# A change to a kernel

A Trainium2 kernel in raw Bass. Each change is traced through the code before it is run; then its result is given, and at the end why.

## The inputs

From the reference program:

~~~python
kernel_name = 'mk_sandwich_d1_jaxref_r8_6006b4'
~~~

The reference program's inputs, by name, type and shape:

~~~text
L0_attn_x: float32 [8, 256, 128]
L0_attn_qkv_w: float32 [384, 128]
L0_attn_out_w: float32 [128, 128]
L0_attn_hex_w: float32 [6, 128]
L0_attn_hamming_lambda_logit: float32 []
L0_attn_q6_w: float32 [6, 128]
L0_attn_transforms: float32 [7, 6, 6]
L0_attn_transform_weights: float32 [16, 7]
L0_attn_scale_logit: float32 []
L0_attn_sips_alpha: float32 [1]
L0_attn_sips_beta: float32 [1]
L0_ffn_Wqkv: float32 [6, 128, 3072]
L0_ffn_q_scale: float32 [6, 64]
L0_ffn_k_scale: float32 [6, 64]
L0_ffn_Wo: float32 [6, 1024, 128]
L0_ffn_ln_g: float32 [6, 128]
L0_ffn_ln_b: float32 [6, 128]
L0_ffn_W1: float32 [6, 128, 682]
L0_ffn_b1: float32 [6, 682]
L0_ffn_W2: float32 [6, 341, 128]
L0_ffn_b2: float32 [6, 128]
~~~

## The kernel

This version passes the check below. Parts that the changes do not touch are left out, as marked.

~~~python
from contextlib import ExitStack
import numpy as np
import concourse.bass as bass
from concourse import mybir
F32 = mybir.dt.float32
F32R = mybir.dt.float32r
BF16 = mybir.dt.bfloat16
I32 = mybir.dt.int32
ALU = mybir.AluOpType
ACT = mybir.ActivationFunctionType
AX = mybir.AxisListType
P = 128
B, T, D = 8, 256, 128
NT = B * T // P
TT = T // P
GH = 16
GD = D // GH
GC = GH // 4
NTR, NB = 7, 6
# ... lines 20 to 26 left out
DIN = D * 4 * 2 // 3
# ... lines 28 to 33 left out
UW = 512
UH = UW // HD
UNITS = tuple((i, j) for half in range(2) for j in (half, 2 + half) for i in range(TT))
NUN = len(UNITS)
RING = 4
NV = 2 * TT
NO = 4
# ... lines 41 to 44 left out
EPS = 1e-5
# ... lines 46 to 51 left out
class Steps:
    def __init__(self, eng, s):
        self.eng, self.s, self.before, self.here = eng, s, 0, 0
    def body(self, before):
        self.before, self.here = before, 0
    def then_wait(self, ins, apart=None):
        self.here += 1
        ins.then_inc(self.s, 1)
        if apart is None:
            self.eng.wait_ge(self.s, self.before + self.here)
        else:
            wait_apart(self.eng, apart, self.s, self.before + self.here)
# ... lines 64 to 67 left out
def rsqrt(nc, step, v, t, y, ready=None):
    step.then_wait(nc.vector.tensor_scalar(y.bitcast(I32), v.bitcast(I32), -0.5, float(RSQRT_MAGIC), ALU.mult, ALU.add))
    step.then_wait(nc.vector.tensor_tensor(t, v, y, ALU.mult))
    step.then_wait(nc.vector.tensor_tensor(t, t, y, ALU.mult))
    step.then_wait(nc.vector.tensor_scalar(t, t, -1.0, RSQRT_SCALE, ALU.add, ALU.mult))
    for k, term in enumerate(RSQRT_TERMS):
        step.then_wait(nc.vector.scalar_tensor_tensor(v, v if k else t, term, t, ALU.add, ALU.mult))
    last = nc.vector.scalar_tensor_tensor(y, v, 1.0, y, ALU.add, ALU.mult)
    if ready is None:
        step.then_wait(last)
    else:
        last.then_inc(ready, 1)
def token_norm(nc, dve, step, src, dst, stat, squared, squares_wanted, squares_ready, k):
    s, m, v, t, y = (stat[:, i, :] for i in range(5))
    step.then_wait(nc.vector.tensor_reduce(s, src, AX.X, ALU.add))
    step.then_wait(nc.vector.tensor_scalar(m, s, 1.0 / D, None, ALU.mult))
    nc.vector.tensor_tensor(dst, src, m.unsqueeze(2).to_broadcast([P, NT, D]), ALU.subtract).then_inc(squares_wanted, 1)
    dve.wait_ge(squares_ready, k)
    step.then_wait(nc.vector.tensor_reduce(s, squared, AX.X, ALU.add))
    step.then_wait(nc.vector.tensor_scalar(v, s, 1.0 / D, EPS, ALU.mult, ALU.add))
    rsqrt(nc, step, v, t, y)
    return y.unsqueeze(2).to_broadcast([P, NT, D])
def build_global(nc, x1, X, idf, idb, stage, x, g_qk, g_v, g_bits, g_out, g_tr, g_trw, g_scal, bit_eye, g_low, g_mask,
                 ident, w_qkv, w_loaded, scratch, inverses):
    ctx = ExitStack()
    with ctx:
        def sb(name, shape, dt=F32):
            return ctx.enter_context(nc.sbuf_tensor("g_" + name, shape, dt))
        def sem(name):
            return ctx.enter_context(nc.semaphore("g_" + name))
        xnT = sb("xnT", [P, NT, P])
        xh = sb("xh", [P, 2, 2 * T], F32R)
        xl = sb("xl", [P, 2, 2 * T], F32R)
        y = sb("y", [P, NT, D])
        stat = sb("stat", [P, 5, NT])
# ... lines 103 to 106 left out
        wv = sb("wv", [P, D])
        wout = sb("wout", [P, D])
# ... lines 109 to 114 left out
        val = sb("val", [P, 2, 2 * TT, GH, 32])
# ... lines 116 to 118 left out
        nmx = sb("nmx", [P, NQ, 4, TT])
# ... lines 120 to 132 left out
        rawb = ctx.enter_context(nc.psum_tensor("g_rawb", [P, 2, 512], F32))
# ... lines 134 to 137 left out
        x_loaded, id_loaded, w_in = sem("x_loaded"), sem("id_loaded"), sem("weights_loaded")
        dev_ready, squared, normed, step_s = sem("dev_ready"), sem("squared"), sem("normed"), sem("vector_step")
        xt_ready, xt_copied, cleared, w_split = sem("xT_ready"), sem("xT_copied"), sem("cleared"), sem("weights_split")
        half_tanh, tw_shifted, tw_exp, tw_ready = sem("half_tanh"), sem("tw_shifted"), sem("tw_exp"), sem("tw_ready")
        twT_ready, twT_copied, mixed, mix_ready, scal_ready = sem("twT_ready"), sem("twT_copied"), sem("mixed"), sem("mix_ready"), sem("scal_ready")
        mix_full, mix_high, pool_step = sem("mix_full"), sem("mix_high"), sem("pool_step")
        xs_ready, aux_ready, aux_high, aux_free = sem("xs_ready"), sem("aux_ready"), sem("aux_high"), sem("aux_free")
        bits_tanh, bits_high, bits_ready = sem("bits_tanh"), sem("bits_high"), sem("bits_ready")
        raw_ready, raw_tanh, scaled, add_ready, scored, exped = (
            sem("raw_ready"), sem("raw_tanh"), sem("scaled"), sem("addend_ready"), sem("scored"), sem("exped"))
        pT_ready, pT_copied, o_ready, o_copied = sem("pT_ready"), sem("pT_copied"), sem("o_ready"), sem("o_copied")
        o_stored, o_back, on_ready = sem("o_stored"), sem("o_back"), sem("on_ready")
        sums_back, sums_inverse, r_stored = sem("sums_back"), sem("sums_inverse"), sem("inverses_stored")
        LOADS, OUT_LAG = 11, 10
        thf, prf, pTf = (t[:].rearrange("p s h k -> p (s h k)") for t in (th, pr, pT))
        xin, squares = (f[:, 0:NT * D].rearrange("p (n d) -> p n d", d=D) for f in (thf, prf))
# ... lines 154 to 157 left out
        four = (rawb[:, 0, :], rawb[:, 1, :], addb[:, 0, :], addb[:, 1, :])
# ... lines 159 to 165 left out
        for p in range(NP):
            rest = projections(p + 1) if p + 1 < NP else []
            for Q in range(8 * p, 8 * p + 8):
                for at in "CAB":
                    if at == "C" and Q % 4 == 2 and Q >= OUT_LAG:
                        step_here = ("out", (Q - OUT_LAG) // 4, 0)
                    elif rest and (Q, at) != (8 * p, "B"):
# ... lines 173 to 175 left out
                    place[Q, at] = len(order)
# ... lines 177 to 189 left out
        def _(sp):
            sp.dma_start(x1[:], x.rearrange("(n p) d -> p n d", p=P)).then_inc(x_loaded, 16)
            sp.dma_start(idf[:], ident).then_inc(id_loaded, 16)
# ... lines 193 to 216 left out
        def _(pool):
            step = Steps(pool, pool_step)
            nc.gpsimd.memset(X[:, :, 0:1], 0.0)
            nc.gpsimd.memset(yf[0:KB, 0:2 * GC * P], 0.0).then_inc(cleared, 1)
            step.then_wait(nc.gpsimd.memset(val[:], 0.0))
# ... lines 222 to 224 left out
            nc.gpsimd.tensor_copy(idb[:], idf[:])
            nc.gpsimd.tensor_copy(wbits_h[:], wbits_in)
            step.then_wait(nc.gpsimd.tensor_copy(wqk_h[:], wqk_in))
            nc.gpsimd.tensor_tensor(wbits_l[:], wbits_in, wbits_h[:].bitcast(F32), ALU.subtract)
            nc.gpsimd.tensor_tensor(wqk_l[:], wqk_in, wqk_h[:].bitcast(F32), ALU.subtract).then_inc(w_split, 1)
            def split_x(p):
# ... lines 231 to 234 left out
                step.then_wait(nc.gpsimd.tensor_copy(xh[:, p % 2, :], src))
# ... lines 236 to 239 left out
            def normalize(b):
# ... lines 241 to 243 left out
                nc.gpsimd.tensor_tensor(on[:], oc[:], oden[:], ALU.mult).then_inc(on_ready, 1)
# ... lines 245 to 258 left out
        def _(act):
            def square(k):
                act.wait_ge(dev_ready, k)
                nc.scalar.activation(squares, xin, ACT.Square).then_inc(squared, 1)
            def aux_step(at):
                if at not in place:
                    return
                project(place[at])
# ... lines 267 to 276 left out
            def tanh(Q, t):
                act.wait_ge(raw_ready, 2 * Q + t + 1)
                nc.scalar.activation(th[:, Q % 2, :, columns(t)], rawb[:].rearrange(by_head, i=2)[:, :, 0:P + P * t], ACT.Tanh,
# ... lines 280 to 296 left out
            nc.scalar.activation(tw[:, 16:16 + NTR], tw[:, 8:8 + NTR], ACT.Exp, scale=1.0 / TEMP,
                                 accum_out=tw[:, 24:25]).then_inc(tw_exp, 1)
            for i in range(NT // 4):
                act.wait_ge(xt_ready, i + 1)
# ... lines 301 to 320 left out
            for i in range(NT // 4):
                act.wait_ge(xt_ready, NT // 4 + i + 1)
                nc.scalar.activation(X[:, 2 * i:2 * i + 2, 1:1 + T], four[i].rearrange("p (b t) -> p b t", b=2), ACT.Copy).then_inc(xt_copied, 1)
        @block.vector
        def _(dve):
            step = Steps(dve, step_s)
            dve.wait_ge(x_loaded, 16)
            r = token_norm(nc, dve, step, x1[:], xin, stat, squares, dev_ready, squared, 1)
            nc.vector.tensor_tensor(xin, xin, r, ALU.mult).then_inc(normed, 1)
            dve.wait_ge(w_in, 16 * (LOADS - 1))
            step.then_wait(nc.vector.tensor_reduce(tw[:, 25:26], tw[:, 0:NTR], AX.X, ALU.max))
            nc.vector.tensor_scalar(tw[:, 8:8 + NTR], tw[:, 0:NTR], tw[:, 25:26], None, ALU.subtract).then_inc(tw_shifted, 1)
            dve.wait_ge(half_tanh, 1)
            nc.vector.tensor_scalar(scal[:, 4:5], scal[:, 4:5], -0.25, -0.25, ALU.mult, ALU.add)
            nc.vector.tensor_scalar(scal[:, 5:6], scal[:, 5:6], -1.0 / NB, -1.0 / NB, ALU.mult, ALU.add)
            nc.vector.tensor_scalar(scal[:, 7:8], scal[:, 2:3], -1.0, None, ALU.mult)
            nc.vector.reciprocal(scal[:, 6:7], scal[:, 3:4]).then_inc(scal_ready, 1)
            dve.wait_ge(tw_exp, 1)
            step.then_wait(nc.vector.reciprocal(tw[:, 26:27], tw[:, 24:25]))
            nc.vector.tensor_scalar(tw[:, 32:32 + NTR], tw[:, 16:16 + NTR], tw[:, 26:27], None, ALU.mult).then_inc(tw_ready, 1)
# ... lines 341 to 345 left out
            for copy in range(3):
                at = 2 * NB * copy + NB
                last = nc.vector.tensor_scalar(mix_in.rearrange("p (h e) -> p h e", h=GH)[:, :, at:at + NB],
                                               ob[0:KB, 0:NB * GH].rearrange("p (e h) -> p h e", e=NB),
                                               scal[0:KB, 5:6], None, ALU.mult)
            step.then_wait(last)
            for e in range(2 * GC):
                last = nc.vector.scalar_tensor_tensor(mix_in[:, P * e:P * e + P], eye[:], scal[0:KB, 4:5],
                                                      mix_in[:, P * e:P * e + P], ALU.mult, ALU.add)
# ... lines 355 to 357 left out
            nc.vector.scalar_tensor_tensor(mix[:], mix_hi.bitcast(F32), low_rows[0:KB, 2:3], mix_in, ALU.mult, ALU.add).then_inc(mix_ready, 1)
            def aux_step(at):
                if at not in place:
                    return
                project(place[at])
            def project(k):
                kind, p, c = order[k]
                if kind == "bits":
# ... lines 366 to 368 left out
                    last = nc.vector.scalar_tensor_tensor(bits_s[:, p % 2, :], high[:, k % 3, :].bitcast(F32), low_rows[:, 3:4], bits[:],
                                                          ALU.mult, ALU.add)
# ... lines 371 to 373 left out
                elif kind == "val":
# ... lines 375 to 378 left out
                    nc.vector.tensor_copy(val[:, p % 2, :, :, 0:GD], aux_bank(k).rearrange("p (t h d) -> p t h d", t=2 * TT, h=GH)).then_inc(aux_free, 1)
                elif kind == "out":
                    dve.wait_ge(aux_ready, k + 1)
                    nc.vector.tensor_copy(y[:, TT * p:TT * p + TT, :], aux[:, 0:T].rearrange("p (t d) -> p t d", t=TT)).then_inc(aux_free, 1)
                else:
# ... lines 384 to 387 left out
                    nc.vector.scalar_tensor_tensor(dst[:, p % 2, c, :], high[:, k % 3, :].bitcast(F32), low_rows[:, low:low + 1], aux_bank(k),
                                                   ALU.mult, ALU.add).then_inc(aux_free, 1)
            def factor(Q, t):
                dve.wait_ge(raw_tanh, 2 * Q + t + 1)
                if t:
                    beside = th[:, Q % 2, :, P:2 * P]
                    nc.vector.tensor_scalar(beside, beside, scal[:, 7:8], None, ALU.mult)
                diagonal = th[:, Q % 2, :, 2 * P * t:2 * P * t + P]
                nc.vector.scalar_tensor_tensor(diagonal, diagonal, scal[:, 7:8], mask[:].unsqueeze(1).to_broadcast([P, 4, P]),
                                               ALU.mult, ALU.add).then_inc(scaled, 1)
            def score(Q, t):
                dve.wait_ge(scaled, 2 * Q + t + 1)
                dve.wait_ge(add_ready, 2 * Q + t + 1)
                for h in range(4):
                    s = th[:, Q % 2, h, columns(t)]
                    nc.vector.tensor_tensor_reduce(s, s, addb[:, h // 2, T * (h % 2):T * (h % 2) + P + P * t], 1.0, 3e38, ALU.add, ALU.min,
# ... lines 404 to 433 left out
            r = token_norm(nc, dve, step, y[:], xin, stat, squares, dev_ready, squared, 2)
            step.then_wait(nc.vector.tensor_tensor(xin, xin, r, ALU.mult))
            step.then_wait(nc.vector.tensor_tensor(x1[:], x1[:], xin, ALU.add))
            r = token_norm(nc, dve, step, x1[:], xin, stat, squares, dev_ready, squared, 3)
            nc.vector.tensor_tensor(xin, xin, r, ALU.mult).then_inc(normed, 1)
        @block.tensor
        def _(pe):
            mm = nc.tensor.matmul
            def to_features():
                for i in range(NT // 4):
                    for q in range(4):
                        last = nc.tensor.transpose(four[i][:, P * q:P * q + P], xin[:, 4 * i + q, :], idf[:])
                    last.then_inc(xt_ready, 1)
            def aux_step(at):
                if at not in place:
                    return
                k = place[at]
                pe.wait_ge(aux_free, k)
                project(k)
            def project(k):
                kind, p, c = order[k]
                bank, s = aux_bank(k), p % 2
                if kind == "bits" or kind == "qk":
                    pe.wait_ge(xs_ready, p + 1)
                    w_hi, w_lo = (wbits_h[:], wbits_l[:]) if kind == "bits" else (wqk_h[:, c, :], wqk_l[:, c, :])
                    mm(bank, w_hi, xh[:, s, :], start=True, stop=False)
                    mm(bank, w_hi, xl[:, s, :], start=False, stop=False)
                    last = mm(bank, w_lo, xh[:, s, :], start=False, stop=True)
                elif kind == "left":
                    pe.wait_ge(bits_ready, p + 1)
                    last = mm(bank, mix[:, P * c:P * c + P], bits_s[0:KB, s, :], start=True, stop=True)
                elif kind == "val":
                    for t in range(2 * TT):
                        last = mm(bank[:, D * t:D * t + D], xnT[:, 4 * p + t, :], wv[:], start=True, stop=True)
                else:
                    pe.wait_ge(on_ready, p + 1)
                    for t in range(TT):
                        last = mm(bank[:, D * t:D * t + D], on[:, P * t:P * t + P], wout[:], start=True, stop=True)
                last.then_inc(aux_ready, 1)
            def raw(Q, t):
                U, p, s, q, at = 2 * Q + t, Q // 8, Q // 8 % 2, Q % 4, T * (Q // 4 % 2)
# ... lines 475 to 478 left out
                for h in (0, 2, 1, 3):
                    c, r0 = 2 * (q // 2) + h % 2, 64 * (q % 2) + 32 * (h // 2)
                    rows = slice(r0, r0 + 32)
                    last = mm(rawb[:, h // 2, T * (h % 2):T * (h % 2) + T], qk[rows, s, c, at + P * t:at + P * t + P], qk[rows, s, GC + c, at:at + T],
                              start=True, stop=True, tile_position=(r0, 0))
                last.then_inc(raw_ready, 1)
            def addend(Q, t):
                U, s, c, at = 2 * Q + t, Q // 8 % 2, Q % 4, T * (Q // 4 % 2)
                if U:
                    pe.wait_ge(scored, 4 * U)
                for i in range(2):
                    for k in range(2):
                        rows = slice(64 * k, 64 * k + 64)
                        last = mm(addb[:, k, T * i:T * i + T], left[rows, s, 2 * c + i, at + P * t:at + P * t + P], bits_s[rows, s, at:at + T],
                                  start=True, stop=True, tile_position=(64 * k, 0))
                last.then_inc(add_ready, 1)
            def transpose_probs(Q, i):
# ... lines 496 to 498 left out
                for h in range(2):
                    for t in range(3):
                        last = nc.tensor.transpose(ptb[:, h, P * t:P * t + P], pr[:, Q % 2, 2 * i + h, P * t:P * t + P], idf[:])
                last.then_inc(pT_ready, 1)
            def weigh_values(Q):
# ... lines 504 to 506 left out
                s, t0 = Q // 8 % 2, TT * (Q // 4 % 2)
                for h in range(4):
                    mm(ob[32 * h:32 * h + 32, 0:T], val[:, s, t0, 4 * (Q % 4) + h, :], pT[:, Q % 2, h, 0:T], start=True, stop=False,
                       tile_position=(0, 32 * h))
                for h in range(4):
                    last = mm(ob[32 * h:32 * h + 32, P:T], val[:, s, t0 + 1, 4 * (Q % 4) + h, :], pT[:, Q % 2, h, T:GS], start=False, stop=True,
# ... lines 513 to 518 left out
            nc.tensor.transpose(ob[0:NTR, 0:GH], tw[:, 32:32 + NTR], idf[0:GH, 0:GH]).then_inc(twT_ready, 1)
            pe.wait_ge(w_in, 16 * (LOADS - 1))
            pe.wait_ge(twT_copied, 1)
            for e in range(NB):
                last = mm(ob[0:KB, GH * e:GH * e + GH], tr[:, e, :], twT[:], start=True, stop=True)
# ... lines 524 to 532 left out
            pe.wait_ge(xt_copied, NT // 4)
# ... lines 534 to 554 left out
def build_layers(nc, x1, X, idf, idb, stage, w_loaded, w_qkv, qk_scale, w_o, ffn_par, w_1, w_2, rot, w_mask, out):
    ctx = ExitStack()
    with ctx:
        def sb(name, shape, dt=F32):
            return ctx.enter_context(nc.sbuf_tensor(name, shape, dt))
        def sem(name):
            return ctx.enter_context(nc.semaphore(name))
        wh = sb("wh", [P, 3 * INNER], F32R)
        wl = sb("wl", [P, 3 * INNER], F32R)
        wo = sb("wo", [P, QC, D])
        w1 = sb("w1", [P, 2 * FC, P])
        w2 = sb("w2", [P, FC, D])
        fpar = sb("fpar", [P, 3 + 2 * FC])
        qks = sb("qks", [P, DEPTH, 2, HD])
        rotb = sb("rotb", [P, 2, TT, 2, HD])
        rots = sb("rots", [P, 2, TT, 2, HD])
# ... lines 571 to 574 left out
        part = sb("part", [P, NUN, UW])
        nrm = sb("nrm", [P, 3, NUN * UH + TT])
# ... lines 577 to 583 left out
        rden = sb("rden", [P, TT, GN])
        O = sb("O", [P, TT, H, HD])
# ... lines 586 to 589 left out
        dg = sb("dg", [P, TT, P])
        t1 = sb("t1", [P, T])
        xn = sb("xn", [P, T])
        center1 = sb("center1", [P, P])
# ... lines 594 to 596 left out
        stat = sb("stat", [P, 5, NT])
        rawb = ctx.enter_context(nc.psum_tensor("rawb", [P, 2, 512], F32))
        wide = ctx.enter_context(nc.psum_tensor("wide", [P, 2, 512], F32))
        scb = ctx.enter_context(nc.psum_tensor("scb", [P, 2, 512], F32))
        tb = ctx.enter_context(nc.psum_tensor("tb", [P, 2, 512], F32))
        const_in, wo_in, ffn_in = sem("constants_loaded"), sem("wo_loaded"), sem("ffn_weights_loaded")
        cleared, wmask_ready, center_set = sem("cleared"), sem("wmask_ready"), sem("center_set")
        v_step, p_step = sem("vector_step"), sem("pool_step")
        w_high, w_low, rot_ready = sem("w_high"), sem("w_low"), sem("rot_ready")
        xs_ready, raw_ready, squared, turned, added, norm_done = (
            sem("xs_ready"), sem("raw_ready"), sem("squared"), sem("turned"), sem("added"), sem("norm_done"))
        root_ready, scaled, tq_ready, tq_copied = sem("root_ready"), sem("qk_scaled"), sem("qkT_ready"), sem("qkT_copied")
        residual = sem("residual_added")
        v_ready, v_copied, v_moved = sem("v_ready"), sem("v_copied"), sem("v_moved")
        s_ready, centered, exped, pt_ready, pt_copied, o_ready, o_read = (
            sem("scores_ready"), sem("centered"), sem("exped"), sem("pT_ready"), sem("pT_copied"), sem("o_ready"), sem("o_read"))
        ot_ready, ot_copied, y_ready, xf_ready = sem("oT_ready"), sem("oT_copied"), sem("y_ready"), sem("xf_ready")
        mean_ready, dev_ready, dsq_ready, var_ready, dg_ready, rs_ready, xn_ready = (
# ... lines 615 to 632 stand in the diff
        def need_apart(eng, s, count):
            if not isinstance(count, int) or count > 0:
                wait_apart(eng, cleared, s, count)
        def probs_at(g, h):
            return h ^ g % 2
        def layers_begun(n):
            return (n + B - 1) // B
        def layer_of(n):
            return n // B
        def walk_layers(eng, step):
            step(0, 0, True, False, False, False, first=0)
            step(1, 1, True, True, False, False)
            step(2, 2, True, True, True, False)
            with eng.Fori(3, B - 1) as b:
                step(b, b, True, True, True, True)
            step(B - 1, B - 1, True, True, True, True, following=1)
            with eng.Fori(1, DEPTH - 1) as l:
                step(l * B, 0, True, True, True, True, first=l)
                with eng.Fori(1, B - 1) as b:
                    step(l * B + b, b, True, True, True, True)
                step(l * B + B - 1, B - 1, True, True, True, True, following=l + 1)
            step(LAST - B, 0, True, True, True, True, first=DEPTH - 1)
            with eng.Fori(1, B) as b:
# ... lines 656 to 662 stand in the diff
            step(1, 1, True, True, False, False)
            step(2, 2, True, True, True, False)
            with eng.Fori(3, B) as b:
                step(b, b, True, True, True, True)
            with eng.Fori(1, DEPTH) as l:
                top(l)
                with eng.Fori(0, B) as b:
# ... lines 670 to 676 stand in the diff
            sp.sem_inc(x_updated, B)
            sp.sem_inc(hid_ready, UP)
            for dst, src in ((rotb[:], rot), (qks[:], qk_scale), (mask_in, w_mask)):
                sp.dma_start(dst, src).then_inc(const_in, 16)
            def load_ffn(l):
                for dst, src in ((w1[:], w_1), (w2[:], w_2), (fpar[:], ffn_par)):
                    sp.dma_start(dst, src[l]).then_inc(ffn_in, 16)
            def layer(l, more):
                move_values(l * B)
                if more:
                    sp.wait_ge(w_low, sp.to_reg(WPARTS * (l + 1)))
# ... lines 688 to 691 left out
                sp.wait_ge(x_updated, sp.to_reg(B + l * B))
# ... lines 693 to 712 left out
        def _(pool):
            step_p = Steps(pool, p_step)
            nc.gpsimd.memset(ones[:], 1.0)
            nc.gpsimd.memset(center1[:], -1.0 / D).then_inc(center_set, 1)
            pool.wait_ge(center_set, 1)
            nc.gpsimd.tensor_tensor(center1[:], center1[:], idf[:], ALU.add)
# ... lines 719 to 729 left out
            def prepare(n, b):
                step_p.body(n * BODY)
                wait_apart(pool, cleared, x_updated, n + 1)
                need_apart(pool, v_ready, n * NV)
                need_apart(pool, added, n * NUN)
                nc.gpsimd.tensor_copy(xh[0:64, WIN:WIN + T], X[0:64, b, 1:1 + T])
                step_p.then_wait(nc.gpsimd.tensor_copy(xh[64:P, WIN:WIN + T], X[64:P, b, 0:T]), cleared)
                nc.gpsimd.tensor_tensor(xl[0:64, WIN:WIN + T], X[0:64, b, 1:1 + T], xh[0:64, WIN:WIN + T].bitcast(F32), ALU.subtract)
                nc.gpsimd.tensor_tensor(xl[64:P, WIN:WIN + T], X[64:P, b, 0:T], xh[64:P, WIN:WIN + T].bitcast(F32),
                                        ALU.subtract).then_inc(xs_ready, 1)
                assert step_p.here == BODY
            def split_low(l, k):
                at = slice(UW * PARTS[k], UW * PARTS[k] + UW)
                pool.wait_ge(w_high, l * WPARTS + k + 1)
                nc.gpsimd.tensor_tensor(wl[:, at], stage[:, at], wh[:, at].bitcast(F32), ALU.subtract).then_inc(w_low, 1)
            def add_turned(n, u):
                pool.wait_ge(turned, n * NUN + u + 1)
                if u == 0:
                    pool.wait_ge(xs_ready, n + 1)
                need(pool, tq_ready, (n - 1) * NUN + u + 1)
                dst = part[:, u, :].rearrange("p (h s e) -> p h s e", s=2, e=HD // 2)
                c, s = (cs[:, u % RING, k, :].rearrange("p (h s e) -> p h s e", s=2, e=HD // 2) for k in range(2))
                nc.gpsimd.tensor_tensor(dst[:, :, 0, :], c[:, :, 0, :], s[:, :, 1, :], ALU.add)
                nc.gpsimd.tensor_tensor(dst[:, :, 1, :], c[:, :, 1, :], s[:, :, 0, :], ALU.add).then_inc(added, 1)
            def apply_norms(a, u, F):
                pool.wait_ge(root_ready, a + 1)
                pool.wait_ge(added, a * NUN + u + 1)
# ... lines 757 to 759 left out
                nc.gpsimd.tensor_tensor(p3, p3, nrm[:, 2, UH * u:UH * u + UH].unsqueeze(2).to_broadcast([P, UH, HD]),
                                        ALU.mult).then_inc(scaled, 1)
            def top(l):
                pass
            def step(n, b, F, A, C, E, first=None, following=None):
                later = first is not None and not (isinstance(first, int) and first == 0)
                if F:
                    prepare(n, b)
                if isinstance(first, int) and first == 0:
                    pool.wait_ge(xs_ready, 1)
                    for k in range(WPARTS):
                        split_low(0, k)
                if A:
                    apply_norms(n-1, 0, F)
                    apply_norms(n-1, 1, F)
                    apply_norms(n-1, 2, F)
                    apply_norms(n-1, 3, F)
                if F:
                    add_turned(n, 0)
                    add_turned(n, 1)
                if A:
                    apply_norms(n-1, 4, F)
                    apply_norms(n-1, 5, F)
                    apply_norms(n-1, 6, F)
                if F:
                    add_turned(n, 2)
                if A:
                    apply_norms(n-1, 7, F)
                if F:
                    add_turned(n, 3)
                    add_turned(n, 4)
                if later:
                    for k in range(3, WPARTS):
                        split_low(first, k)
                if following is not None:
                    for k in range(3):
                        split_low(following, k)
                if F:
                    add_turned(n, 5)
                    add_turned(n, 6)
                    add_turned(n, 7)
            walk_layers(pool, step)
        @block.scalar
        def _(act):
            def top(l):
                pass
            def square(n, u):
                act.wait_ge(raw_ready, n * NUN + u + 1)
                if u % 2 == 0:
                    need(act, norm_done, n * (NUN // 2) + u // 2 - 1)
                nc.scalar.activation(sq[:, u % RING, :], rawb[:, u % 2, :], ACT.Square).then_inc(squared, 1)
            def copy_qk(a, u):
                i, j = UNITS[u]
                act.wait_ge(tq_ready, a * NUN + u + 1)
# ... lines 814 to 817 left out
                nc.scalar.activation(dst, wide[:, u % 2, :].rearrange("p (c t) -> p c t", c=4), ACT.Copy).then_inc(tq_copied, 1)
            def copy_values(n, j):
# ... lines 820 to 822 left out
                half, i = j // TT, j % TT
# ... lines 824 to 832 left out
            def copy_oT(t, k):
                if k == 0:
                    need(act, y_ready, t)
                act.wait_ge(ot_ready, t * NO + k + 1)
                i, c = k % 2, 4 * (k // 2)
                if i == 0:
                    dst, src = OT[:, c:c + 4, 0:P], wide[:, 0, :].rearrange("p (c q) -> p c q", c=4)
                else:
                    dst = OT[:, c:c + 4, P:T].rearrange("p c (a q) -> p c a q", a=2)
                    src = wide[:, 1, :].rearrange("p (c a q) -> p c a q", c=4, a=2)[:, :, ::-1, :]
                nc.scalar.activation(dst, src, ACT.Copy).then_inc(ot_copied, 1)
            def diagonals(r, n):
                act.wait_ge(root_ready, n)
                for i in range(TT):
                    last = nc.scalar.activation(dg[:, i, :], idf[:], ACT.Copy, scale=nrm[:, 2, NORMS + i:NORMS + i + 1])
                last.then_inc(dg_ready, 1)
            def split_high(l, k):
                if k == 0:
                    act.wait_ge(w_loaded, 16 * (l + 1))
                if not isinstance(l, int) or l > 0:
                    if k < 4:
                        act.wait_ge(raw_ready, l * B * NUN - NUN + 2 * k + 2)
                    else:
                        act.wait_ge(v_ready, l * B * NV - NV + 2 * (k - 4) + 2)
                at = slice(UW * PARTS[k], UW * PARTS[k] + UW)
                nc.scalar.activation(wh[:, at], stage[:, at], ACT.Copy).then_inc(w_high, 1)
            def align(t, bt):
                act.wait_ge(residual, t + 1)
                need(act, mean_ready, t)
                nc.scalar.activation(xf[0:64, :], X[0:64, bt, 1:1 + T], ACT.Copy)
                nc.scalar.activation(xf[64:P, :], X[64:P, bt, 0:T], ACT.Copy).then_inc(xf_ready, 1)
# ... lines 864 to 867 left out
            def square_dev(t):
                act.wait_ge(dev_ready, t + 1)
                need(act, var_ready, t)
                nc.scalar.activation(dsq[:], dev[:], ACT.Square, scale=D ** -0.5).then_inc(dsq_ready, 1)
# ... lines 872 to 877 left out
            def step(n, b, F, A, C, E, first=None, following=None):
# ... lines 879 to 943 left out
                        split_high(following, k)
                if A:
                    probs(a, 2)
                    copy_pT(a, 2)
                if F:
                    square(n, 6)
                if A:
                    probs(a, 3)
                    copy_pT(a, 3)
                if F:
                    copy_values(n, 0)
# ... lines 955 to 965 stand in the diff
            A_BODY = 2 * NG
            E_BODY = 1
            a_step = sem("vector_attention_step")
            e_step = sem("vector_ffn_step")
            step_a, step_e = Steps(dve, a_step), Steps(dve, e_step)
            def scale_rotation(l, k):
                if k == 0:
                    dve.wait_ge(const_in, 16 * CONSTS)
                nc.vector.tensor_tensor(
                    rots[:, k, :, :, :].rearrange("p i c d -> p (i c) d"), rotb[:, k, :, :, :].rearrange("p i c d -> p (i c) d"),
                    qks[:, bass.ds(l, 1), k, :].to_broadcast([P, 2 * TT, HD]), ALU.mult).then_inc(rot_ready, 1)
# ... lines 977 to 979 left out
            def rotate(n, u):
                i, j = UNITS[u]
                dve.wait_ge(squared, n * NUN + u + 1)
                need(dve, added, n * NUN + u + 1 - RING)
                dst = cs[:, u % RING, :, :].rearrange("p k (h d) -> p k h d", d=HD)
                src = rawb[:, u % 2, :].rearrange("p (h d) -> p h d", d=HD).unsqueeze(1).to_broadcast([P, 2, UH, HD])
                tab = rots[:, j // 2, i, :, :].unsqueeze(2).to_broadcast([P, 2, UH, HD])
                nc.vector.tensor_tensor(dst, src, tab, ALU.mult).then_inc(turned, 1)
            def sum_squares(n, u):
                dve.wait_ge(squared, n * NUN + u + 2)
                nc.vector.tensor_reduce(nrm[:, 0, UH * u:UH * u + 2 * UH],
                                        sq[:, u % RING:u % RING + 2, :].rearrange("p k (h d) -> p (k h) d", d=HD), AX.X, ALU.add).then_inc(norm_done, 1)
            def roots(n, t, F, C):
                lo, hi = 0 if F else NORMS, NORMS + TT if C else NORMS
                v, s, y = (nrm[:, i, lo:hi] for i in range(3))
                if F:
                    dve.wait_ge(norm_done, (n + 1) * (NUN // 2))
                    need(dve, scaled, n * NUN)
                    last = nc.vector.tensor_scalar(nrm[:, 0, 0:NORMS], nrm[:, 0, 0:NORMS], NORM_FLOOR, None, ALU.max)
                if C:
                    dve.wait_ge(var_ready, t + 1)
                    last = nc.vector.tensor_scalar(nrm[:, 0, NORMS:NORMS + TT], tb[:, 0, 0:TT], EPS, None, ALU.add)
                step_v.then_wait(last)
                rsqrt(nc, step_v, v, s, y, root_ready)
                wait_apart(dve, cleared, root_ready, n + 1)
            def center(a, g):
# ... lines 1006 to 1008 left out
                step_a.then_wait(nc.vector.tensor_reduce(mx[:, g % 2, :], s3, AX.X, ALU.max))
                nc.vector.tensor_tensor(pr[:, g % 2, :].rearrange("p (u k) -> p u k", u=NB32), s3,
                                        mx[:, g % 2, :].unsqueeze(2).to_broadcast([P, NB32, KW]), ALU.subtract).then_inc(centered, 1)
            def take_o(a, g):
                dve.wait_ge(o_ready, a * NG + g + 1)
                if g == 0:
                    need(dve, ot_ready, a * NO)
                ov = wide[:, :, 0:GN * VW].rearrange("p i (h v) -> p i h v", h=GN)
                step_a.then_wait(nc.vector.reciprocal(rden[:].unsqueeze(3), ov[:, :, :, HD:VW]))
                nc.vector.tensor_tensor(O[:, :, GN * g:GN * g + GN, :], ov[:, :, :, 0:HD],
                                        rden[:].unsqueeze(3).to_broadcast([P, TT, GN, HD]), ALU.mult).then_inc(o_read, 1)
            def add_attention(t, bt):
                dve.wait_ge(y_ready, t + 1)
                nc.vector.tensor_tensor(X[:, bt, 1:1 + T], X[:, bt, 1:1 + T], tb[:, 1, 0:T], ALU.add).then_inc(residual, 1)
            def norm_x(r):
# ... lines 1024 to 1026 left out
                step_e.then_wait(nc.vector.tensor_tensor(t1[:], dev[:], tb[:, 0, 0:T], ALU.mult))
                nc.vector.tensor_scalar(xn[:], t1[:], fpar[:, 0:1], fpar[:, 1:2], ALU.mult, ALU.add).then_inc(xn_ready, 1)
            def gate(r, j):
                dve.wait_ge(gelu_ready, r * FC + j + 1)
                nc.vector.scalar_tensor_tensor(hid[:, j, :], tb[:, j % 2, T:2 * T], fpar[:, 3 + j:4 + j], gl[:, j % 2, :],
                                               ALU.add, ALU.mult).then_inc(hid_ready, 1)
            def add_ffn(r, br):
                dve.wait_ge(y2_ready, r + 1)
                nc.vector.scalar_tensor_tensor(X[:, br, 1:1 + T], tb[:, 0, 0:T], fpar[:, 2:3], X[:, br, 1:1 + T],
                                               ALU.add, ALU.add).then_inc(x_updated, 1)
            def step(n, b, F, A, C, E, first=None):
                a, t, r = n - 1, n - 2, n - 3
                bt, br = (b + B - 2) % B, (b + B - 3) % B
                step_v.body(n * V_BODY)
# ... lines 1041 to 1092 left out
                assert step_a.here == (A_BODY if A else 0) and step_v.here == (V_BODY if F or C else 0)
                assert step_e.here == (E_BODY if E else 0)
            dve.wait_ge(cleared, 1)
            step(0, 0, True, False, False, False, first=0)
            step(1, 1, True, True, False, False)
            step(2, 2, True, True, True, False)
            with dve.Fori(3, B) as b:
                step(b, b, True, True, True, True)
            with dve.Fori(1, DEPTH) as l:
                step(l * B, 0, True, True, True, True, first=l)
                with dve.Fori(1, B) as b:
                    step(l * B + b, b, True, True, True, True)
            step(LAST, 0, False, True, True, True)
# ... lines 1106 to 1117 stand in the diff
            def top(l):
                pass
            def raw(n, l, u):
                i, j = UNITS[u]
                if u == 0:
                    pe.wait_ge(xs_ready, n + 1)
                if u % 2 == 0:
                    pe.wait_ge(w_low, WPARTS * l + 1 + u // 2)
                need(pe, squared, n * NUN + u - 1)
                need(pe, turned, n * NUN + u - 1)
                ps, cols = rawb[:, u % 2, :], slice(UW * j, UW * j + UW)
                x_hi, x_lo = xh[:, WIN + P * i:WIN + P * i + P], xl[:, WIN + P * i:WIN + P * i + P]
                mm(ps, x_hi, wh[:, cols], start=True, stop=False)
                mm(ps, x_hi, wl[:, cols], start=False, stop=False)
                mm(ps, x_lo, wh[:, cols], start=False, stop=True).then_inc(raw_ready, 1)
            def values(n, l, j):
                half, i = j // TT, j % TT
# ... lines 1135 to 1142 left out
                mm(ps, x_hi, wh[:, cols], start=True, stop=False)
                mm(ps, x_hi, wl[:, cols], start=False, stop=False)
                mm(ps, x_lo, wh[:, cols], start=False, stop=True).then_inc(v_ready, 1)
            def transpose_qk(a, u, C):
                pe.wait_ge(scaled, a * NUN + u + 1)
                if u < 2:
                    if C:
                        pe.wait_ge(ot_copied, (a - 1) * NO + 3 + u)
                else:
                    pe.wait_ge(tq_copied, a * NUN + u - 1)
                for c in range(4):
                    last = nc.tensor.transpose(wide[:, u % 2, P * c:P * c + P], part[:, u, P * c:P * c + P], idf[:])
# ... lines 1155 to 1157 left out
            def scores(a, pair):
                wait_apart(pe, cleared, tq_copied, a * NUN + (NUN // 2 if pair == 0 else NUN))
# ... lines 1160 to 1164 left out
                for g in groups:
                    for h in range(GN):
                        r0, m0 = score_tile(g, h)
                        mm(scb[m0:m0 + WIN, g % 2, :], idb[r0:r0 + HD, r0:r0 + WIN], wmask[r0:r0 + HD, :], start=True, stop=False,
                           tile_position=(r0, m0))
                for at, u in enumerate(BLOCKS):
                    for g in groups:
                        for h in range(GN):
                            c, (r0, m0) = 2 * g + h // 2, score_tile(g, h)
                            last = mm(scb[m0:m0 + WIN, g % 2, KW * at:KW * at + KW], qT[r0:r0 + HD, c, WIN * u:WIN * u + WIN],
                                      kT[r0:r0 + HD, c, WIN * u:WIN * u + KW], start=False, stop=at == NB32 - 1, tile_position=(r0, m0))
                        if at == NB32 - 1:
                            last.then_inc(s_ready, 1)
            def transpose_probs(a, g):
                pe.wait_ge(exped, a * NG + g + 1)
                for u in range(NU):
                    last = nc.tensor.transpose(scb[:, g % 2, P * u:P * u + P], pr[:, g % 2, P * u:P * u + P], idf[:])
                last.then_inc(pt_ready, 1)
            def weigh_values(a, g):
                wait_apart(pe, cleared, pt_copied, a * NG + g + 1)
                if g == 0:
                    pe.wait_ge(tq_copied, (a + 1) * NUN)
# ... lines 1187 to 1189 left out
                for h in range(GN):
                    p0 = WIN * probs_at(g, h)
                    for at, u in enumerate(BLOCKS):
                        k0, q0 = KW * (at % 2), WIN * (u % 4 ^ 2 * (u // 4))
                        last = mm(wide[q0:q0 + WIN, u // 4, VW * h:VW * h + VW], pT[k0:k0 + KW, g % 2, at // 2, p0:p0 + WIN],
                                  V[k0:k0 + KW, at // 2, GN * g + h, :], start=True, stop=True, tile_position=(k0, q0))
                last.then_inc(o_ready, 1)
            def transpose_o(t, k):
                if k == 0:
                    pe.wait_ge(o_read, (t + 1) * NG)
                elif k >= 2:
                    pe.wait_ge(ot_copied, t * NO + k - 1)
                i, c0 = k % 2, 4 * (k // 2)
                for c in range(c0, c0 + 4):
                    last = nc.tensor.transpose(wide[:, k % 2, P * (c - c0):P * (c - c0) + P],
                                               O[:, i, 2 * c:2 * c + 2, :].rearrange("p h d -> p (h d)"), idf[:])
                last.then_inc(ot_ready, 1)
            def project_out(t, half):
# ... lines 1208 to 1210 left out
                pe.wait_ge(ot_copied, t * NO + 2 * half + 2)
                for c in range(4 * half, 4 * half + 4):
                    last = mm(tb[:, 1, 0:T], wo[:, c, :], OT[:, c, :], start=c == 0, stop=c == QC - 1)
                if half == 1:
                    last.then_inc(y_ready, 1)
            def means(t, E):
# ... lines 1217 to 1219 left out
                mm(tb[:, 1, 0:T], center1[:], xf[:], start=True, stop=True).then_inc(mean_ready, 1)
            def variances(t, E):
                if E:
                    pe.wait_ge(x_updated, B + t)
                pe.wait_ge(dsq_ready, t + 1)
                for i in range(TT):
                    last = mm(tb[:, 0, i:i + 1], dsq[:, P * i:P * i + P], ones[:, 0:1], start=True, stop=True)
                last.then_inc(var_ready, 1)
            def spread_root(r):
                pe.wait_ge(dg_ready, r + 1)
                for i in range(TT):
                    last = mm(tb[:, 0, P * i:P * i + P], ones[:], dg[:, i, :], start=True, stop=True)
                last.then_inc(rs_ready, 1)
            def hidden(r, j, C):
                if j == 0:
                    pe.wait_ge(ffn_in, 16 * FFN_PARTS * layers_begun(r + 1))
                    pe.wait_ge(xn_ready, r + 1)
                if j == 1:
                    if C:
                        pe.wait_ge(residual, r + 2)
                elif j == 2:
                    pe.wait_ge(hid_ready, UP + r * FC + 1)
                mm(tb[:, j % 2, 0:T], w1[:, FC + j, :], xn[:], start=True, stop=True)
                mm(tb[:, j % 2, T:2 * T], w1[:, j, :], xn[:], start=True, stop=True).then_inc(h_ready, 1)
            def ffn_out(r):
                pe.wait_ge(hid_ready, UP + (r + 1) * FC)
                for j in range(FC):
                    last = mm(tb[:, 0, 0:T], w2[:, j, :], hid[:, j, :], start=j == 0, stop=j == FC - 1)
                last.then_inc(y2_ready, 1)
            def step(n, b, F, A, C, E):
# ... lines 1250 to 1265 left out
                if E:
                    spread_root(r)
# ... lines 1268 to 1272 left out
                if E:
                    hidden(r, 0, C)
                if A:
                    transpose_qk(a, 2, C)
                if E:
                    hidden(r, 1, C)
# ... lines 1279 to 1284 left out
                if E:
                    hidden(r, 2, C)
# ... lines 1287 to 1303 left out
                if E:
                    ffn_out(r)
# ... lines 1306 to 1314 left out
                    transpose_probs(a, 2)
                if F:
                    raw(n, l, 7)
                if A:
                    weigh_values(a, 2)
                    transpose_probs(a, 3)
                if F:
                    values(n, l, 0)
                if A:
                    weigh_values(a, 3)
                if F:
# ... lines 1326 to 1338 stand in the diff
            return ctx.enter_context(nc.sbuf_tensor(name, shape, dt))
        x1 = sb("x1", [P, NT, D])
        X = sb("X", [P, B, 1 + T])
        idf = sb("idf", [P, P])
        idb = sb("idb", [P, P], BF16)
        stage = sb("stage", [P, 3 * INNER])
        w_loaded = ctx.enter_context(nc.semaphore("w_loaded"))
        scratch = nc.dram_tensor("scratch", (P, GC * T), F32, kind="Internal").ap()
        inverses = nc.dram_tensor("inverses", (4, GC * T), F32, kind="Internal").ap()
        build_global(nc, x1, X, idf, idb, stage, a["x"], a["g_qk"], a["g_v"], a["g_bits"], a["g_out"], a["g_tr"], a["g_trw"],
                     a["g_scal"], a["bit_eye"], a["g_low"], a["g_mask"], a["ident"], a["w_qkv"], w_loaded, scratch, inverses)
        build_layers(nc, x1, X, idf, idb, stage, w_loaded, a["w_qkv"], a["qk_scale"], a["w_o"], a["ffn_par"], a["w_1"], a["w_2"],
                     a["rot"], a["w_mask"], out)
def constants():
# ... lines 1353 to 1374 left out
    def by_token(first, second):
        return np.concatenate([first, second], 0).T.reshape(TT, P, HD)
# ... lines 1377 to 1380 left out
def lay_out(i):
    f = np.float32
    i = {k: np.asarray(v) for k, v in i.items()}
    a = dict(x=i["L0_attn_x"].reshape(B * T, D))
    wt = i["L0_attn_qkv_w"].T
    g_qk = np.zeros((P, 2 * GC, 4, 32), f)
    heads = wt[:, 0:2 * D].reshape(P, 2, 2, 2, 2, 2, GD).transpose(0, 1, 2, 5, 3, 4, 6).reshape(P, 2 * GC, 4, GD)
# ... lines 1388 to 1390 left out
    a["g_v"] = wt[:, 2 * D:]
    g_bits = np.zeros((P, 2, 64), f)
    for at in range(0, KB, 2 * NB):
        g_bits[:, :, at:at + NB] = i["L0_attn_hex_w"].T[:, None, :]
        g_bits[:, :, at + NB:at + 2 * NB] = i["L0_attn_q6_w"].T[:, None, :]
# ... lines 1396 to 1407 left out
    a["w_o"] = i["L0_ffn_Wo"].reshape(DEPTH, QC, P, D).transpose(0, 2, 1, 3)
    w_1 = np.zeros((DEPTH, D, 2, FC * P), f)
    w_1[:, :, :, 0:DIN] = i["L0_ffn_W1"].reshape(DEPTH, D, 2, DIN)
    a["w_1"] = w_1.reshape(DEPTH, D, 2 * FC, P)
    w_2 = np.zeros((DEPTH, FC * P, D), f)
    w_2[:, 0:DIN] = i["L0_ffn_W2"]
    a["w_2"] = w_2.reshape(DEPTH, FC, P, D).transpose(0, 2, 1, 3)
# ... lines 1415 to 1421 left out
def kernel(**inputs):
# ... lines 1423 to 1427 left out
    out = nc.dram_tensor("out_dram", (B * T, D), F32, kind="ExternalOutput").ap()
    build(nc, aps, out)
    r = run_bass_kernel_spmd(nc, [{k + "_dram": v for k, v in arrays.items()}], core_ids=[0])
    return r.results[0]["out_dram"].reshape(B, T, D)
~~~

## The check

Each version is built for the chip and then run in the instruction-level simulator with its race detector on. The run must end, and the outputs must be finite and agree with the reference within bounds. A version can fail by a data race, a semaphore race, a deadlock, NaN or inf, wrong values, a read of memory that it has not written, or a refusal by the build. The simulator fills memory that was never written with NaN and refuses most reads of bytes that still belong to an earlier tile.

## Change 1, to the kernel above

~~~diff
--- before.py
+++ after.py
@@ -615,18 +615,18 @@
             sem("mean_ready"), sem("dev_ready"), sem("dsq_ready"), sem("var_ready"), sem("diagonal_ready"), sem("rstd_ready"), sem("xn_ready"))
         h_ready, gelu_ready, hid_ready, y2_ready, x_updated = (
             sem("hidden_ready"), sem("gelu_ready"), sem("gated"), sem("ffn_ready"), sem("x_updated"))
-        xt_ready, fdev_ready, fsquared, finished, stored = (
-            sem("xT_ready"), sem("final_dev_ready"), sem("final_squared"), sem("finished"), sem("stored"))
+        xt_ready, fsquared, finished, stored = sem("xT_ready"), sem("final_squared"), sem("finished"), sem("stored")
         LAST = DEPTH * B
+        EARLY = 6 * TT
         NORMS = NUN * UH
         V_BODY = 1 + RSQRT_STEPS - 1
         CONSTS, FFN_PARTS, WPARTS, VMOVES = 3, 3, 6, 3
         PARTS = (0, 2, 1, 3, 4, 5)
         partf = part[:].rearrange("p a t -> p (a t)")
         mask_in = partf[:, NUN * UW - NB32 * KW:NUN * UW]
-        fdev = partf[:, 0:NT * D].rearrange("p (n d) -> p n d", d=D)
-        fy = partf[:, NT * D:2 * NT * D].rearrange("p (n d) -> p n d", d=D)
         fsq = stage[:, 0:NT * D].rearrange("p (n d) -> p n d", d=D)
+        def centered_tile(k):
+            return (rawb, wide)[k // 8][:, k // 4 % 2, P * (k % 4):P * (k % 4) + P]
         def need(eng, s, count):
             if not isinstance(count, int) or count > 0:
                 eng.wait_ge(s, count)
@@ -656,7 +656,6 @@
                 step(LAST - B + b, b, True, True, True, True)
             step(LAST, 0, False, True, True, True)
             step(LAST + 1, 1, False, False, True, True)
-            step(LAST + 2, 2, False, False, False, True)
         def walk(eng, top, step):
             top(0)
             step(0, 0, True, False, False, False)
@@ -670,7 +669,6 @@
                     step(l * B + b, b, True, True, True, True)
             step(LAST, 0, False, True, True, True)
             step(LAST + 1, 1, False, False, True, True)
-            step(LAST + 2, 2, False, False, False, True)
         block = ctx.enter_context(nc.Block())
         @block.sync
         def _(sp):
@@ -955,11 +953,16 @@
                     square(n, 7)
                     copy_values(n, 1)
             walk_layers(act, step)
-            act.wait_ge(fdev_ready, 1)
-            nc.scalar.activation(fsq, fdev, ACT.Square).then_inc(fsquared, 1)
+            step(LAST + 2, 2, False, False, False, True)
+            for k in range(NT):
+                act.wait_ge(xt_ready, 2 * (k // 4) + 2)
+                nc.scalar.activation(fsq[:, k, :], centered_tile(k), ACT.Square, accum_out=stat[:, 0, k:k + 1]).then_inc(fsquared, 1)
+            tokens = out.rearrange("(n p) d -> p n d", p=P)
             act.wait_ge(finished, 1)
-            act.dma_start(out.rearrange("(n p) d -> p n d", p=P), x1[:]).then_inc(stored, 16)
-            act.wait_ge(stored, 16)
+            act.dma_start(tokens[:, 0:EARLY, :], x1[:, 0:EARLY, :]).then_inc(stored, 16)
+            act.wait_ge(finished, 2)
+            act.dma_start(tokens[:, EARLY:NT, :], x1[:, EARLY:NT, :]).then_inc(stored, 16)
+            act.wait_ge(stored, 32)
         @block.vector
         def _(dve):
             step_v = Steps(dve, v_step)
@@ -1106,12 +1109,14 @@
             step(LAST + 1, 1, False, False, True, True)
             step(LAST + 2, 2, False, False, False, True)
             step_v.body((LAST + 2) * V_BODY)
-            for i in range(NT // 4):
-                dve.wait_ge(xt_ready, i + 1)
-                step_v.then_wait(nc.vector.tensor_copy(fy[:, 4 * i:4 * i + 4, :], (rawb, wide)[i // 2][:, i % 2, :].rearrange("p (n d) -> p n d", n=4)))
-            f = token_norm(nc, dve, step_v, fy, fdev, stat, fsq, fdev_ready, fsquared, 1)
-            step_v.then_wait(nc.vector.tensor_tensor(fdev, fdev, f, ALU.mult))
-            nc.vector.tensor_tensor(x1[:], x1[:], fdev, ALU.add).then_inc(finished, 1)
+            for lo, hi in ((0, EARLY), (EARLY, NT)):
+                total, v, t, y = (stat[:, q, lo:hi] for q in (0, 2, 3, 4))
+                dve.wait_ge(fsquared, hi)
+                step_v.then_wait(nc.vector.tensor_scalar(v, total, 1.0 / D, EPS, ALU.mult, ALU.add))
+                rsqrt(nc, step_v, v, t, y)
+                for k in range(lo, hi):
+                    last = nc.vector.scalar_tensor_tensor(x1[:, k, :], centered_tile(k), stat[:, 4, k:k + 1], x1[:, k, :], ALU.mult, ALU.add)
+                last.then_inc(finished, 1)
         @block.tensor
         def _(pe):
             mm = nc.tensor.matmul
@@ -1326,13 +1331,25 @@
                     values(n, l, 1)
             pe.wait_ge(wmask_ready, 1)
             walk(pe, top, step)
-            pe.wait_ge(x_updated, B + LAST)
-            for i in range(NT // 4):
-                for q in range(4):
-                    k = 4 * i + q
-                    last = nc.tensor.transpose((rawb, wide)[i // 2][:, i % 2, P * q:P * q + P],
-                                               X[:, k // TT, 1 + P * (k % TT):1 + P * (k % TT) + P], idf[:])
+            def center_tokens(b):
+                pe.wait_ge(x_updated, LAST + b + 1)
+                for k in range(TT * b, TT * b + TT):
+                    at = 1 + P * (k % TT)
+                    last = mm(centered_tile(k), X[:, b, at:at + P], center1[:], start=True, stop=True)
                 last.then_inc(xt_ready, 1)
+            r = LAST - 1
+            spread_root(r)
+            hidden(r, 0, False)
+            hidden(r, 1, False)
+            hidden(r, 2, False)
+            pe.wait_ge(squared, LAST * NUN)
+            pe.wait_ge(turned, LAST * NUN)
+            pe.wait_ge(ot_copied, LAST * NO)
+            for b in range(4):
+                center_tokens(b)
+            ffn_out(r)
+            for b in range(4, B):
+                center_tokens(b)
 def build(nc, a, out):
     with ExitStack() as ctx:
         def sb(name, shape, dt=F32):
~~~

### Trace

1. The hunks in order.
 - Semaphores and names: `fdev_ready`, `fdev` and `fy` go. `EARLY = 6 * TT` = 12 arrives, with `centered_tile(k)`, which places k 0-7 in `rawb` and 8-15 in `wide`, four [P,128] tiles per bank.
 - `walk_layers` and `walk`: `step(LAST + 2, ...)` is removed from both.
 - Scalar tail: an explicit `step(LAST + 2, ...)`, 16 squares from PSUM into `fsq` with `accum_out` in `stat[:, 0, k]`, and two output DMAs on `stored`.
 - Vector tail: copies and `token_norm` are replaced by two rounds (0-12, 12-16) of rsqrt and in-place updates of `x1`.
 - Tensor tail: the last E step is written out, with centering matmuls per batch replacing transposes; `xt_ready` counts batches.

2. Who loses the removed step? `walk_layers` serves Pool and Scalar. On Pool, F and A are false and `first`/`following` are None, so every printed branch of its `step` is skipped. Scalar calls the step itself with the same arguments. Vector prints its own `step(LAST + 2, ...)`. `walk(pe, top, step)` serves Tensor. Its replacement must reproduce the E part: `spread_root`, `hidden` 0, 1, 2, `ffn_out`. `DIN` = 341 gives three 128-row pieces, consistent with exactly three `hidden` calls. Parts of that step are left out; the printed E calls match one for one.

3. With r = LAST-1 the counts are: `spread_root` waits `dg_ready` LAST; `hidden(r, 0)` waits `ffn_in` 16·3·DEPTH, as `layers_begun(LAST)` = (8·DEPTH+7)//8 = DEPTH; `hidden(r, 2)` waits `hid_ready` UP + 3r + 1. C is False, as it was in the removed step, so the `residual` wait is absent in both forms. `tb` is used in the same order.

4. Is `pe.wait_ge(x_updated, LAST + b + 1)` the right count? Sync adds B first; `add_ffn` adds one per r. Batch b of the last layer has r = LAST-8+b, after which the count is 8 + LAST-8+b+1 = LAST+b+1. For b = 0 it is LAST+1, for b = 3 LAST+4, for b = 7 LAST+8, the old total. Could unordered increments meet it? Sync's B precedes every Vector increment, because Pool's first `prepare` waits for 1 and only Sync can supply it; thereafter one engine increments in order. Closed.

5. Deadlock? Batches 0-3 need r up to LAST-5, finished before the last `ffn_out`. Batches 4-6 need r up to LAST-2. Batch 7 needs `add_ffn(LAST-1)`, which needs `y2_ready` from `ffn_out(r)`, and that is issued before the second loop. Scalar finishes its E step before waiting `xt_ready`, so the GELUs that `hidden(r, 2)` and `ffn_out` rely on are not behind that wait. Vector finishes `add_ffn` before waiting `fsquared`. No cycle appears.

6. Do the early matmuls overwrite `rawb` while it is being read? Its printed readers are `square` (Scalar) and `rotate` (Vector). The Tensor engine waits `squared` and `turned` at LAST·NUN, with NUN = 8 increments per body over LAST bodies. If `values` also used it (its bank lines are left out), the value copies of body LAST-1 must precede the attention of step LAST, whose outputs feed the `ot_copied` count waited for here.

7. `wide` is read by `copy_qk`, `take_o` and `copy_oT`. The last writer is `transpose_o` for t = LAST-1, after `o_read`; the last reader signals `ot_copied`, waited for at LAST·NO. The earlier `tq_copied` and `o_read` waits lie before that on the same engine. Nothing in the final E stage writes `wide`, as `hidden`, `spread_root` and `ffn_out` all name `tb`.

8. Does a bank see two engines at once? The Trainium skill's PSUM page says same-bank accesses by different engines collide, even two reads. Bank i holds batches 2i and 2i+1. Scalar waits `2 * (k // 4) + 2`: k = 0-3 wait 2, 4-7 wait 4, 8-11 wait 6, 12-15 wait 8. `last.then_inc` sits once per `center_tokens` call, so both batches of the bank are complete first. Vector round one waits `fsquared` 12 and reads banks 0-2, while Scalar may only be on bank 3. Round two waits 16, when Scalar is done with PSUM. Closed by `EARLY` falling on a bank boundary (12 = 3·4).

9. Arithmetic. `mm(centered_tile(k), X[:, b, at:at + P], center1[:])` gives X.T @ (I - 1/D): tokens on partitions, features centered. `center1` is symmetric, so its use as the moving operand is fine, and the earlier `means` chain puts its writing long before. Offset 1 + P·(k % 2) matches the removed transpose, and both operands are F32. Each tile is one start/stop matmul; a later `start` in the bank clears only bits, not the finished data, per the PSUM page.

10. Variance: sum of squares in `stat[:, 0, k]`, then v = total/D + EPS, rsqrt into `stat[:, 4]`. That equals the second half of the old `token_norm`, whose mean step is now in the matmul. The update is centered · y + x1, the same result as before. `accum_out` with an increment on the same activation also appears for `tw_exp`. Are any `stat` bytes read before written? Row 0 comes from Scalar behind `fsquared`; rows 2, 3 and 4 are written by the tensor_scalar and `rsqrt` before they are read.

11. Vector hazards: each `rsqrt` step uses `then_wait`, including the last since `ready` is None, so the pointer scalar `stat[:, 4, k:k+1]` is settled. `step_v.body((LAST + 2) * V_BODY)` agrees with the LAST+2 earlier bodies, and `here` keeps growing through both rounds. Each update has one PSUM tensor input, one SBUF tensor, and writes exactly over its own input; legal by the PSUM page.

12. `fsq` lies in `stage`. Its last readers are `split_high` on the same Scalar engine and `split_low` on Pool; the latter's `w_low` is waited for by Tensor's last-layer `raw` calls (parts through 4 in print; the `values` wait is left out). `xt_ready` comes after all those matmuls, and last-layer values could not be right without the final part. The writes are disjoint slices.

13. Output: `finished` 1 follows tiles 0-11, since only the last of an in-order Vector run increments. The first DMA reads 0:12 while Vector writes 12:16, which is disjoint in `x1` and `out`. Two DMAs share `stored`, but the only wait is for the full 32, so the skill's partial-count hazard does not arise.

14. Leftover names: `fdev_ready`, `fdev` and `fy` have no printed user. `mask_in` still finds `partf`. No buffer is added.

15. Forecast: no fault was found. The riskiest new access is the centering into `rawb` and `wide`, closed by the `squared`, `turned` and `ot_copied` waits at LAST totals, with the two-batch `xt_ready` wait keeping banks apart. The remaining doubt lies in omitted step lines. The version should pass.

Verdict before the run: it passes the check (chance of passing: 90 in 100).

### Result

The version passed the check. It also gave the right result on a Trainium2 chip.

## Why change 1 passed

A near version failed with a data race:

~~~text
PsumBankConflict: PSUM bank conflict (core 0): Activation READ(rawb) and the earlier PE WRITE(rawb) both use PSUM bank 0, partitions 0-31, and nothing orders them: the earlier instruction is PE instruction #20276 and engine Activation is only synchronized with PE instructions through #20274.
Prior Instruction I-10583 :  PE Matmult out=[dt.float32@rawb_set+384:[[1024, 128], [1, 128]]] in=[dt.float32@center1_set:[[128, 128], [1, 128]], dt.float32@X_set+386:[[2056, 128], [1, 128]]] start_tensor_calc=True stop_tensor_calc=True tile_size=(128, 128) tile_position=(0, 0)  update:S[xT_ready]++1
[cut]
~~~

From that version to this one:

~~~diff
--- before.py
+++ after.py
@@ -956,5 +956,5 @@
             step(LAST + 2, 2, False, False, False, True)
             for k in range(NT):
-                act.wait_ge(xt_ready, k // TT + 1)
+                act.wait_ge(xt_ready, 2 * (k // 4) + 2)
                 nc.scalar.activation(fsq[:, k, :], centered_tile(k), ACT.Square, accum_out=stat[:, 0, k:k + 1]).then_inc(fsquared, 1)
             tokens = out.rearrange("(n p) d -> p n d", p=P)
~~~

The change lets Scalar read centered tokens straight out of PSUM while Tensor is still centering later batches. Each bank of `rawb` and `wide` holds four tiles, that is two batches, and `center_tokens` increments `xt_ready` once per batch of TT = 2 tiles. So a finished batch does not mean a quiet bank.

`act.wait_ge(xt_ready, 2 * (k // 4) + 2)` holds Scalar until both batches of the bank are written: 2, 4, 6, 8 for the four groups of k.

The near version waited `k // TT + 1`. For k = 0 and 1 that is 1, met after batch 0 alone, while batch 1 still writes tiles 2 and 3 of the same bank. The message shows this: the matmul at `rawb_set+384` is tile 3, reading `X_set+386` (batch 1, offset 129), and it carries the `xT_ready` increment. Activation was synchronized only through PE #20274, two instructions before #20276. The bytes differ, but the bank and partitions are shared; the PSUM page of the Trainium skill says that is a collision, at disjoint columns too.

On the Vector side, `EARLY` = 12 ends on a bank edge, and `dve.wait_ge(fsquared, hi)` keeps Vector off a bank that Scalar still reads.

The trace in hindsight. The forecast was right, and step 8 decided it: it computed the waits 2, 4, 6, 8 and gave the bank, not the tile, as the unit, which is what the near version got wrong. Step 15 named the same wait as part of the closing line. Steps 2, 6 and 12 rest partly on left-out lines: the rest of the removed Tensor step, the bank used by `values`, and its `w_low` wait. The passing run, with the race detector on, settles those doubts for the simulator; the chip gave the right result as well.

To carry over. When one engine starts reading PSUM tiles while Tensor is still filling others, check that each wait counts every write to the bank in the quadrants being read, not just to the tile being read, unless that write is itself held back until the read is done.
